# A change to a kernel

A Trainium2 kernel in raw Bass. Each change is traced through the code before it is run; then its result is given, and at the end why.

## The inputs

From the reference program:

~~~python
kernel_name = 'mk_flamingo_gated_d1_seqx_r2_1c6727'
~~~

The reference program's inputs, by name, type and shape:

~~~text
x: float32 [4, 1024, 512]
ctx_1024: float32 [4, 64, 512]
g_xattn: float32 [1]
g_ffn: float32 [1]
L0_xattn_w_q: float32 [512, 1024]
L0_xattn_w_k: float32 [512, 1024]
L0_xattn_w_v: float32 [512, 1024]
L0_xattn_w_o: float32 [1024, 512]
L0_ffn_w_gate: float32 [1536, 512]
L0_ffn_w_up: float32 [1536, 512]
L0_ffn_w_down: float32 [512, 1536]
~~~

## The kernel

This version passes the check below. Parts that the changes do not touch are left out, as marked.

~~~python
from contextlib import ExitStack
import concourse.bass as bass
from concourse import mybir
F32 = mybir.dt.float32
F32R = mybir.dt.float32r
I16 = mybir.dt.int16
U16 = mybir.dt.uint16
ALU = mybir.AluOpType
ACT = mybir.ActivationFunctionType
X = mybir.AxisListType.X
RMAX = bass.bass_isa.ReduceOp.max
P = 128
B, S, H = 4, 1024, 512
CK = 64
HEADS, HD = 16, 64
INNER = HEADS * HD
I = 1536
TOK = B * S
KT = H // P
PAIRS = HEADS // 2
IT = I // P
QT = TOK // P
BQ = S // P
FT = TOK // 512
BLK = 32
NBLK = 512 // BLK
LN_EPS = 1e-5
TINY = 1e-12
QMAX = 32767.0
SIG_ONE = 65536.0
SCALE = HD ** -0.5
LEAD = {}
def at(sem, base, n):
    assert n + LEAD[sem.name] >= 1, (sem.name, n)
    return sem, base + (n + LEAD[sem.name])
def head_starts(pool, sems):
    for s in sems:
        if LEAD[s.name]:
            pool.sem_inc(s, LEAD[s.name])
def flamingo_block(nc, x, ctx, g_xattn, g_ffn, w_q, w_k, w_v, w_o, w_gate, w_up, w_down, out):
# ... lines 41 to 43 left out
    wsc = [[nc.dram_tensor(f"w{n}_{part}", (P, IT * 512), F32).ap() for part in ("hi", "lo")]
           for n in ("gate", "up", "down")]
    x1_d = nc.dram_tensor("x1_d", (TOK, H), F32).ap()
    xn_d = nc.dram_tensor("xn_d", (TOK, H), F32).ap()
    x_d = [nc.dram_tensor(f"xs{part}_d", (FT, P, KT * 512), F32).ap() for part in ("h", "l")]
    gate_d = nc.dram_tensor("gate_d", (QT, P, IT * P), F32).ap()
    up_d = nc.dram_tensor("up_d", (QT, P, IT * P), F32).ap()
# ... lines 51 to 53 left out
    with ExitStack() as top:
        phase_sems = []
        def sb(scope, name, shape, dt):
            return scope.enter_context(nc.sbuf_tensor(name, shape, dt))
        def pb(scope, name, n=512):
            return scope.enter_context(nc.psum_tensor(name, [P, n], F32))
        def sem(name, lead=0):
            s = nc.alloc_semaphore(name=name)
            LEAD[s.name] = lead
            phase_sems.append(s)
            return s
        def lasting(name):
            s = nc.alloc_semaphore(name=name)
            LEAD[s.name] = 0
            return s
        def release_sems():
            nc.clear_and_free_semaphores(phase_sems)
            nc.all_engine_barrier()
            phase_sems.clear()
# ... lines 73 to 88 left out
        with ExitStack() as ff:
            W = [sb(ff, f"W{part}", [P, IT, 512], F32R) for part in ("h", "l")]
            w_in = [[sem(f"w_{n}_in{c}") for c in range(4)] for n in ("gate", "up", "down")]
            x_pair = [[sb(ff, f"xp{part}{n}", [P, KT, 512], F32R) for part in ("h", "l")] for n in range(2)]
            first_u = [sem(f"x_u_in{n}") for n in range(2)]
            load_w = [lambda eng, c, d=d, s=s: load_weights(eng, W, d, s, c) for d, s in zip(wsc, w_in)]
# ... lines 95 to 100 left out
ROUNDS = 4
def load_weights(eng, W, d, w_in, c):
    for part, src in zip(W, d):
        eng.dma_start(part[:, 3 * c:3 * c + 3, :].bitcast(F32),
                      src.rearrange("p (i k) -> p i k", k=512)[:, 3 * c:3 * c + 3, :]).then_inc(w_in[c], 16)
class Jobs:
    def __init__(self, mk, ph, tag, R, NJ, bank):
        nc, sb, pb, sem, _ = mk
        self.R, self.NJ = R, NJ
# ... lines 110 to 117 left out
        self.bank = bank
# ... lines 119 to 124 left out
def blocks(ap):
    return ap.rearrange("p (b k) -> p b k", k=BLK)
def spread(ap):
    return ap.unsqueeze(2).to_broadcast([P, NBLK, BLK])
def job_load(sp, J, i, q, src):
    sp.wait_ge(*at(J.deq_done, J.R * i, q - J.NJ + 1))
    sp.sem_inc(J.apart, 1)
    sp.dma_start(J.w[q % J.NJ][:, :], src).then_inc(J.loaded[q % J.NJ], 16)
def job_scale(dve, J, i, q):
    n = q % J.NJ
    dve.wait_ge(*at(J.loaded[n], 16 * (J.R // J.NJ) * i, 16 * (q // J.NJ + 1)))
    dve.tensor_reduce(J.mx[:, n, :], blocks(J.w[n][:, :]), X, ALU.max, apply_absolute_value=True).then_inc(J.max_done, 1)
    dve.wait_ge(*at(J.max_done, J.R * i, q + 1))
    dve.tensor_scalar(J.s[:, n, :], J.mx[:, n, :], 1.0 / 7.0, TINY, ALU.mult, ALU.max).then_inc(J.scale_done, 1)
    dve.wait_ge(*at(J.scale_done, J.R * i, q + 1))
    dve.reciprocal(J.inv[:, n, :], J.s[:, n, :]).then_inc(J.inv_done, 1)
def job_divide(pool, J, i, q):
    n = q % J.NJ
    pool.wait_ge(*at(J.inv_done, J.R * i, q + 1))
    pool.tensor_tensor(blocks(J.w[n][:, :]), blocks(J.w[n][:, :]), spread(J.inv[:, n, :]), ALU.mult).then_inc(J.div_done, 1)
def job_integer(dve, J, i, q):
    n = q % J.NJ
    dve.wait_ge(*at(J.div_done, J.R * i, q + 1))
    dve.tensor_scalar(J.q[n][:, :], J.w[n][:, :], 1.0, None, ALU.mult).then_inc(J.int_done, 1)
    dve.wait_ge(*at(J.int_done, J.R * i, q + 1))
    dve.wait_ge(*at(J.turned, J.R * i, q - J.NJ + 1))
    dve.tensor_tensor(blocks(J.d[n][:, :]), blocks(J.q[n][:, :]), spread(J.s[:, n, :]), ALU.mult).then_inc(J.deq_done, 1)
def job_turn(pe, J, i, q, ident):
    n, m = q % J.NJ, q % len(J.bank)
    pe.wait_ge(*at(J.lo_done, J.R * i, q - len(J.bank) + 1))
    pe.wait_ge(*at(J.deq_done, J.R * i, q + 1))
    for kt in range(4):
        mm = pe.transpose(J.bank[m][:, kt * P:(kt + 1) * P], J.d[n][:, kt * P:(kt + 1) * P], ident[:, :])
    mm.then_inc(J.turned, 1)
def job_hi(act, J, i, q):
    n, m = q % J.NJ, q % len(J.bank)
    act.wait_ge(*at(J.stored[n], 32 * (J.R // J.NJ) * i, 32 * (q // J.NJ)))
    act.wait_ge(*at(J.turned, J.R * i, q + 1))
    act.activation(J.hi[n][:, :], J.bank[m][:, :], ACT.Copy).then_inc(J.hi_done, 1)
def job_lo(dve, J, i, q):
    n, m = q % J.NJ, q % len(J.bank)
    dve.wait_ge(*at(J.stored[n], 32 * (J.R // J.NJ) * i, 32 * (q // J.NJ)))
    dve.wait_ge(*at(J.hi_done, J.R * i, q + 1))
    dve.tensor_tensor(J.lo[n][:, :], J.bank[m][:, :], J.hi[n][:, :].bitcast(F32), ALU.subtract).then_inc(J.lo_done, 1)
def job_store(sp, J, i, q, dsts):
    n = q % J.NJ
    sp.wait_ge(*at(J.lo_done, J.R * i, q + 1))
    for part, dst in zip((J.hi[n], J.lo[n]), dsts):
        src = part[:, :].bitcast(F32)
        if len(dst.shape) == 3:
            src = src.rearrange("p (i h) -> p i h", h=P)
        sp.dma_start(dst, src).then_inc(J.stored[n], 16)
def by_input(w, r, c):
    return [d[:, bass.ds(r * (3 * 512) + c * 512, 512)] for d in w]
def diagonal(act, t, bd, b, done):
    for a in range(2):
        rows = slice(a * 64, a * 64 + 64)
        act.activation(bd[rows, :, a * 64:a * 64 + 64], t[rows, :, bass.ds(CK * b, CK)], ACT.Copy).then_inc(done, 1)
def front_phase(mk, xf, cf, weights, g_xattn, g_ffn, w_src, w_dst, x1_d, xn_d, ident, mask, half, xmx, cols):
# ... lines 184 to 186 left out
    with ExitStack() as ph:
# ... lines 188 to 198 left out
        pTh = sb(ph, "pTh", [P, INNER], F32R)
# ... lines 200 to 212 left out
        pT = pb(ph, "pT", 1024)
        pX = pb(ph, "pX")
        pO = pb(ph, "pO")
        JB = 4
        J = Jobs(mk, ph, "pj", JB, 2, [pX])
        with ExitStack() as early:
            wk = sb(early, "wk", [P, KT, INNER], F32)
            wv = sb(early, "wv", [P, KT, INNER], F32)
            wq = sb(early, "wq", [P, KT, INNER], F32)
            cx = sb(early, "cx", [P, 2, H], F32)
            cT = sb(early, "cT", [P, KT, B * CK], F32)
        Ah = sb(ph, "Ah", [P, KT, INNER], F32R)
        Al = sb(ph, "Al", [P, KT, INNER], F32R)
# ... lines 226 to 234 left out
        (stats_done, mean_done, eps_done, rstd_done, xn_done, xT_ps, xh_done, xl_done,
         s_ps, max_done, sub_done, exp_done, sum_done, rec_done, prob_done,
         o_ps, x1_done, stats2_done, mean2_done, eps2_done, rstd2_done, x2_done, x2max_done) = (sem(n, 8) for n in
            """stats mean eps rstd xn xT_ps xh xl s_ps max sub exp sum rec prob
               o_ps x1 stats2 mean2 eps2 rstd2 x2 x2max""".split())
        pT_ps, pTh_done, pTl_done = (sem(n, 16) for n in ("pT_ps", "pTh", "pTl"))
        kbd_set, vbd_set = sem("kbd_set"), sem("vbd_set")
        apart_p = sem("apart_p")
        masked, apart, sx_red, sx_spread, sx_scale = (sem(n) for n in ("masked", "apart", "sx_red", "sx_spread", "sx_scale"))
        ch_ps, ch_hi, ch_lo = sem("ch_ps"), sem("ch_hi"), sem("ch_lo", 2)
# ... lines 245 to 247 left out
        NCH = 16
        HC = INNER // 2
        def schedule(eng, step):
            for k in range(-2, 3):
                step(0, k, lambda j: j >= 0, False)
            with eng.Fori(0, B - 1) as b:
                for k in range(3, BQ + 3):
                    step(b, k, lambda j: True, True)
            for k in range(3, BQ + 3):
                step(B - 1, k, lambda j: j < BQ, False)
        def matrices(k, have):
            if k in (0, 1):
                return k, 0
            if k in (BQ, BQ + 1) and have(k):
                return k - BQ, 1
            return None, 0
        def job_at(k, jobs, delay):
            q = k - 3 - delay
            return q if jobs and 0 <= q < JB else None
        def job_src(b, q):
            q, b = q % JB, b + q // JB
            return w_src[q][bass.ds(b % 3, 1), :, :].rearrange("a p k -> (a p) k")
        def job_dst(b, q):
            return [d[:, bass.ds(q * (3 * 512) + b * 512, 512)] for d in w_dst]
        halves = [slice(h * 512, h * 512 + 512) for h in range(2)]
        def part(s, b, j, h):
            return at(s, 2 * BQ * b, 2 * j + h + 1)
        def tile(s, b, j):
            return at(s, BQ * b, j + 1)
        @block.sync
        def _(sp):
            def load(w, d, s, r):
                sp.dma_start(w[:, :, r * HC:(r + 1) * HC],
                             d.rearrange("(t p) n -> p t n", p=P)[:, :, r * HC:(r + 1) * HC]).then_inc(s[r], 16)
            def load_x(j):
                sp.dma_start(xin[j][:, :], xf[j * P:(j + 1) * P, :]).then_inc(x_in[j], 16)
# ... lines 284 to 298 left out
            def step(b, k, have, jobs):
# ... lines 300 to 308 left out
                q = job_at(k, jobs, 2)
                if q is not None:
                    job_store(sp, J, b, q, job_dst(b, q))
                q = job_at(k, jobs, 1)
                if q is not None:
                    job_load(sp, J, b, q + J.NJ, job_src(b, q + J.NJ))
            schedule(sp, step)
# ... lines 316 to 321 left out
        def _(pool):
# ... lines 323 to 334 left out
            def rstd(b, j, mv_, rs_, mean_s, eps_s, rstd_s, used):
                n = j % 2
                pool.wait_ge(*tile(mean_s, b, j))
                pool.wait_ge(*tile(used, b, j - 2))
                pool.tensor_tensor(rs_[:, n, 0:1], mv_[:, n, 1:2], half[:, 1:2], ALU.add).then_inc(eps_s, 1)
                pool.wait_ge(*at(eps_s, 2 * BQ * b, 2 * j + 1))
                pool.tensor_tensor(rs_[:, n, 1:2], rs_[:, n, 0:1], half[:, 0:1], ALU.pow).then_inc(eps_s, 1)
                pool.wait_ge(*at(eps_s, 2 * BQ * b, 2 * j + 2))
                pool.sem_inc(apart_p, 1)
                pool.tensor_scalar(rs_[:, n, 2:3], mv_[:, n, 0:1], rs_[:, n, 1:2], -1.0, ALU.mult, ALU.mult).then_inc(rstd_s, 1)
            def step(b, k, have, jobs):
# ... lines 346 to 355 left out
                q = job_at(k, jobs, 0)
                if q is not None:
                    job_divide(pool, J, b, q)
            schedule(pool, step)
        @block.scalar
        def _(act):
            act.dma_start(RAW_X, g_xattn.unsqueeze(0).to_broadcast([P, 1])).then_inc(g_in, 16)
            act.dma_start(RAW_F, g_ffn.unsqueeze(0).to_broadcast([P, 1])).then_inc(g_in, 16)
            def normal(b, j, to, src, mv_, rs_, done):
                n = j % 2
                act.activation(to[n][:, :], src[:, :], ACT.Identity, bias=rs_[:, n, 2:3], scale=rs_[:, n, 1:2]).then_inc(done, 1)
            def step(b, k, have, jobs):
                which, ahead = matrices(k, have)
                if k == 5 and have(BQ):
                    diagonal(act, kT, kbd, b + 1, kbd_set)
                    diagonal(act, vT, vbd, b + 1, vbd_set)
                if have(k - 2):
                    j = k - 2
                    act.wait_ge(*tile(o_ps, b, j - 1))
                    for h, cs in enumerate(halves):
                        act.wait_ge(*part(pT_ps, b, j, h))
                        act.activation(pTh[:, cs], pT[:, cs], ACT.Copy).then_inc(pTh_done, 1)
                q = job_at(k, jobs, 2)
                if q is not None:
                    job_hi(act, J, b, q)
                def exponentials():
                    if have(k - 1):
                        j = k - 1
                        act.wait_ge(*tile(sub_done, b, j))
                        act.activation(pr[j % 2][:, :], pr[j % 2][:, :], ACT.Exp).then_inc(exp_done, 1)
                def high():
                    if have(k + 1):
                        j = k + 1
                        act.wait_ge(*tile(xT_ps, b, j))
                        act.wait_ge(*tile(s_ps, b, j - 2))
                        act.activation(xh[j % 2][:, :], pX[:, :], ACT.Copy).then_inc(xh_done, 1)
                def normals():
                    if have(k - 3):
                        j = k - 3
                        act.wait_ge(*tile(rstd2_done, b, j))
                        act.wait_ge(*at(x2_out[j % 2], 8 * BQ * b, 16 * (j // 2)))
                        act.wait_ge(*tile(x2max_done, b, j - 2))
                        normal(b, j, x2, x1[j % 2], mv2, rs2, x2_done)
                    if have(k + 2) and k + 2 >= 2:
                        j = k + 2
                        act.wait_ge(*tile(rstd_done, b, j))
                        act.wait_ge(*tile(xT_ps, b, j - 2))
                        normal(b, j, xn, xin[j % BQ], mv, rs, xn_done)
                if which != 0:
                    exponentials()
                    high()
                for n in range(8) if which is not None else ():
                    if which == 0 and n == 2:
                        exponentials()
                    act.wait_ge(*at(ch_ps, NCH * b, NCH * ahead + 8 * which + n + 1))
                    if which == 0:
                        act.activation(Ah[:, n // 2, (n % 2) * 512:(n % 2 + 1) * 512], pT[:, (n % 2) * 512:(n % 2 + 1) * 512],
                                       ACT.Copy, scale=SCALE).then_inc(ch_hi, 1)
                    else:
                        act.activation(Vh[:, n, :], pT[:, (n % 2) * 512:(n % 2 + 1) * 512], ACT.Copy).then_inc(ch_hi, 1)
                if which == 0:
                    high()
                normals()
            def copied(dst, src, ready, count, done):
                act.wait_ge(ready, count)
                act.activation(dst.rearrange("p a b -> p (a b)"), src, ACT.Copy).then_inc(done, 1)
# ... lines 422 to 443 left out
        def _(dve):
            def chunk_low(b, ahead, which, n):
                dve.wait_ge(*at(ch_hi, NCH * b, NCH * ahead + 8 * which + n + 1))
                bank = pT[:, (n % 2) * 512:(n % 2 + 1) * 512]
                if which == 0:
                    cs = slice((n % 2) * 512, (n % 2 + 1) * 512)
                    dve.scalar_tensor_tensor(out=Al[:, n // 2, cs], in0=bank, scalar=SCALE, in1=Ah[:, n // 2, cs].bitcast(F32),
                                             op0=ALU.mult, op1=ALU.subtract).then_inc(ch_lo, 1)
                else:
                    dve.tensor_tensor(Vl[:, n, :], bank, Vh[:, n, :].bitcast(F32), ALU.subtract).then_inc(ch_lo, 1)
            def scores_down(b, j):
                n = j % 2
                s3 = pS[n][:, :].rearrange("p (h c) -> p h c", c=CK)
                p3 = pr[n][:, :].rearrange("p (h c) -> p h c", c=CK)
                dve.wait_ge(*tile(s_ps, b, j))
                dve.wait_ge(*part(pT_ps, b, j - 2, 1))
                src = s3
                if j % BQ == 0:
                    dve.tensor_tensor(p3, s3, mask[:, :].unsqueeze(1).to_broadcast([P, HEADS, CK]), ALU.add).then_inc(masked, 1)
                    dve.wait_ge(masked, b + (j // BQ + 1))
                    src = p3
                dve.tensor_reduce(smx[:, n, :], src, X, ALU.max).then_inc(max_done, 1)
                dve.wait_ge(*tile(max_done, b, j))
                dve.tensor_tensor(p3, src, smx[:, n, :].unsqueeze(2).to_broadcast([P, HEADS, CK]), ALU.subtract).then_inc(sub_done, 1)
            def statistics(b, j):
                n = j % 2
                dve.wait_ge(*at(x_in[j % BQ], 16 * b, 16 * (j // BQ + 1)))
                dve.wait_ge(*tile(mean_done, b, j - 2))
                dve.bn_stats(st[:, n, :], xin[j % BQ][:, :]).then_inc(stats_done, 1)
                dve.wait_ge(*tile(stats_done, b, j))
                dve.wait_ge(*tile(xn_done, b, j - 2))
                dve.sem_inc(apart, 1)
                dve.bn_aggr(mv[:, n, :], st[:, n, :]).then_inc(mean_done, 1)
            def residual(b, j):
                n = j % 2
                dve.wait_ge(*tile(o_ps, b, j))
                dve.wait_ge(*at(x1_out[n], 8 * BQ * b, 16 * (j // 2)))
                dve.wait_ge(*tile(x2_done, b, j - 2))
                dve.scalar_tensor_tensor(out=x1[n][:, :], in0=pO[:, :], scalar=TG_X, in1=xin[j % BQ][:, :],
                                         op0=ALU.mult, op1=ALU.add).then_inc(x1_done, 1)
                dve.wait_ge(*tile(x1_done, b, j))
                dve.bn_stats(st2[:, n, :], x1[n][:, :]).then_inc(stats2_done, 1)
                dve.wait_ge(*tile(stats2_done, b, j))
                dve.sem_inc(apart, 1)
                dve.bn_aggr(mv2[:, n, :], st2[:, n, :]).then_inc(mean2_done, 1)
            def sums(b, j):
                n = j % 2
                dve.wait_ge(*tile(exp_done, b, j))
                dve.tensor_reduce(ssum[:, n, :], pr[n][:, :].rearrange("p (h c) -> p h c", c=CK), X, ALU.add).then_inc(sum_done, 1)
                dve.wait_ge(*tile(sum_done, b, j))
                dve.wait_ge(*tile(prob_done, b, j - 2))
                dve.reciprocal(srec[:, n, :], ssum[:, n, :]).then_inc(rec_done, 1)
            def largest(b, j):
                dve.wait_ge(*tile(x2_done, b, j))
                dve.tensor_reduce(xmx[:, bass.ds(BQ * b + j, 1)], x2[j % 2][:, :], X, ALU.max,
                                  apply_absolute_value=True).then_inc(x2max_done, 1)
            def step(b, k, have, jobs):
                which, ahead = matrices(k, have)
                chunks = [lambda n=n: chunk_low(b, ahead, which, n) for n in range(8)] if which is not None else []
                def some(n):
                    for _ in range(min(n, len(chunks))):
                        chunks.pop(0)()
                if have(k - 2):
                    j = k - 2
                    for h, cs in enumerate(halves):
                        dve.wait_ge(*part(pTh_done, b, j, h))
                        dve.tensor_tensor(pTl[:, cs], pT[:, cs], pTh[:, cs].bitcast(F32), ALU.subtract).then_inc(pTl_done, 1)
                q = job_at(k, jobs, 2)
                if q is not None:
                    job_lo(dve, J, b, q)
                early = which is not None or not have(BQ)
                if early and have(k - 3):
                    residual(b, k - 3)
                if have(k - 1):
                    scores_down(b, k - 1)
                if not early and have(k - 3):
                    residual(b, k - 3)
                q = job_at(k, jobs, 1)
                if q is not None:
                    job_integer(dve, J, b, q)
                if which == 0:
                    some(2)
                if have(k + 2) and k + 2 >= 2:
                    statistics(b, k + 2)
                some(2 if which == 0 else 1)
                q = job_at(k, jobs, 0)
                if q is not None:
                    job_scale(dve, J, b, q)
                if have(k - 1):
                    sums(b, k - 1)
                some(2 if which == 0 else 3)
                if which == 0:
                    some(8)
                if have(k + 1):
                    j = k + 1
                    dve.wait_ge(*tile(xh_done, b, j))
                    dve.wait_ge(*tile(s_ps, b, j - 2))
                    dve.tensor_tensor(xl[j % 2][:, :], pX[:, :], xh[j % 2][:, :].bitcast(F32), ALU.subtract).then_inc(xl_done, 1)
                some(2)
                if have(k - 3):
                    largest(b, k - 3)
                some(8)
            for j in range(2):
                statistics(0, j)
            schedule(dve, step)
            dve.wait_ge(*at(x2max_done, 0, QT))
            dve.tensor_reduce(T0, xmx[:, :], X, ALU.max).then_inc(sx_red, 1)
            dve.wait_ge(sx_spread, 1)
            dve.tensor_reduce(T1, pX[:, 0:P], X, ALU.max).then_inc(sx_scale, 1)
            dve.wait_ge(sx_scale, 1)
            dve.tensor_scalar(S_X, T1, 1.0 / QMAX, TINY, ALU.mult, ALU.max).then_inc(sx_scale, 1)
            dve.wait_ge(sx_scale, 2)
            dve.reciprocal(INV_X, S_X).then_inc(sx_scale, 1)
            dve.wait_ge(sx_scale, 3)
        @block.tensor
        def _(pe):
            def chunk(b, ahead, which, n):
                pe.wait_ge(*at(ch_lo, NCH * b, NCH * ahead + 8 * which + n - 1))
                bank = pT[:, (n % 2) * 512:(n % 2 + 1) * 512]
                if which == 0:
                    if n == 0:
                        pe.wait_ge(kbd_set, 2 * b + 2 * ahead + 2)
                    for q in range(4):
                        pair = (n % 2) * 4 + q
                        mm = pe.matmul(bank[:, q * P:(q + 1) * P], wqT[:, pair, (n // 2) * P:(n // 2 + 1) * P],
                                       kbd[:, pair, :], start=True, stop=True)
                else:
                    if n == 0:
                        pe.wait_ge(vbd_set, 2 * b + 2 * ahead + 2)
                        pe.wait_ge(wo_in, 16)
                    mm = pe.matmul(bank, vbd[:, n, :], wo[:, n, :], start=True, stop=True)
                mm.then_inc(ch_ps, 1)
            def values(b, k, have):
                which, ahead = matrices(k, have)
                j = k - 2
                if have(j):
                    pe.wait_ge(*tile(x1_done, b, j - 1))
                for p in range(PAIRS):
                    cs = slice(p * P, (p + 1) * P)
                    if have(j):
                        if p % 4 == 0:
                            pe.wait_ge(*part(pTl_done, b, j, p // 4))
                        for ps_, vs in ((pTh, Vh), (pTh, Vl), (pTl, Vh)):
                            mm = pe.matmul(pO[:, :], ps_[:, cs], vs[:, p, :],
                                           start=(p == 0 and ps_ is pTh and vs is Vh),
                                           stop=(p == PAIRS - 1 and ps_ is pTl))
                        if p == PAIRS - 1:
                            mm.then_inc(o_ps, 1)
                    if which is not None:
                        chunk(b, ahead, which, p)
            def scores(b, k):
                pe.wait_ge(*tile(xl_done, b, k))
                pe.wait_ge(*tile(sub_done, b, k - 2))
                for kt in range(KT):
                    cs = slice(kt * P, (kt + 1) * P)
                    if k % BQ == 0:
                        pe.wait_ge(*at(ch_lo, NCH * b, NCH * (k // BQ) + 2 * kt + 2))
                    for xs, As in ((xh, Ah), (xh, Al), (xl, Ah)):
                        for hf in range(2):
                            mm = pe.matmul(pS[k % 2][:, hf * 512:(hf + 1) * 512], xs[k % 2][:, cs],
                                           As[:, kt, hf * 512:(hf + 1) * 512],
                                           start=(kt == 0 and xs is xh and As is Ah),
                                           stop=(kt == KT - 1 and xs is xl))
                mm.then_inc(s_ps, 1)
            def step(b, k, have, jobs):
                which, ahead = matrices(k, have)
                if have(k - 2):
                    j = k - 2
                    pe.wait_ge(*tile(prob_done, b, j))
                    pe.wait_ge(*part(pTl_done, b, j - 1, 1))
                    for p in range(PAIRS):
                        if k % BQ == 2 and p % 4 == 0:
                            pe.wait_ge(*at(ch_lo, NCH * b, NCH * (k // BQ) + NCH - 1 + p // 4))
                        mm = pe.transpose(pT[:, p * P:(p + 1) * P], pr[j % 2][:, p * P:(p + 1) * P], ident[:, :])
                        if p % 4 == 3:
                            mm.then_inc(pT_ps, 1)
                def turn_x():
                    if have(k + 1):
                        j = k + 1
                        pe.wait_ge(*tile(xn_done, b, j))
                        pe.wait_ge(*tile(xl_done, b, j - 1))
                        q = job_at(k, jobs, 2)
                        if q is not None:
                            pe.wait_ge(*at(J.lo_done, JB * b, q + 1))
                        for kt in range(KT):
                            mm = pe.transpose(pX[:, kt * P:(kt + 1) * P], xn[j % 2][:, kt * P:(kt + 1) * P], ident[:, :])
                        mm.then_inc(xT_ps, 1)
                if which != 0:
                    if have(k) and k >= 0:
                        scores(b, k)
                    turn_x()
                values(b, k, have)
                if which == 0:
                    turn_x()
                    scores(b, k)
                q = job_at(k, jobs, 1)
                if q is not None:
                    pe.wait_ge(*tile(xl_done, b, k + 1))
                    job_turn(pe, J, b, q, ident)
            pe.wait_ge(id_set, 1)
            pe.wait_ge(ctx_in, 16)
            for kt in range(KT):
                for t in range(2):
                    mm = pe.transpose(pw[kt // 2][:, (kt % 2) * 256 + t * P:(kt % 2) * 256 + (t + 1) * P],
                                      cx[:, t, kt * P:(kt + 1) * P], ident[:, :])
# ... lines 649 to 651 left out
            def project(w, r, s_in, ready, s_ps):
                pe.wait_ge(s_in[r // 2], 16)
                for s, n in ready:
                    pe.wait_ge(s, n)
                for a in range(2):
                    for kt in range(KT):
                        mm = pe.matmul((pk, pv)[r % 2][:, a * 256:(a + 1) * 256], w[:, kt, (2 * r + a) * P:(2 * r + a + 1) * P],
                                       cT[:, kt, :], start=(kt == 0), stop=(kt == KT - 1))
                mm.then_inc(s_ps, 1)
# ... lines 661 to 675 left out
def gate_phase(mk, xn_d, x_d, x_pair, gate_d, wsc, w_src, W, w_in, load_w, ident, S_X, INV_X, GPOS, GNEG):
    nc, sb, pb, sem, sems = mk
    with ExitStack() as ph:
        Wh, Wl = W
        xh, xl = ([pair[part] for pair in x_pair] for part in range(2))
        xr = [sb(ph, f"xr{n}", [P, 4, H], F32) for n in range(2)]
        xq = [sb(ph, f"gxq{n}", [P, KT, 512], I16) for n in range(2)]
        gmx = sb(ph, "gmx", [P, 2, FT * IT], F32)
        NS = 4
        stage = [sb(ph, f"gst{n}", [P, 512], F32) for n in range(NS)]
        JR = 6
        NJ = 3
        J = Jobs(mk, ph, "gj", JR, NJ, [pb(ph, "gjbank")])
# ... lines 689 to 698 left out
        def job_src(i, q):
            r = i + q // JR
            q = q % JR
            if isinstance(r, int):
                return w_src[1 + q // 3][r, q % 3, :, :]
            return w_src[1 + q // 3][bass.ds(r, 1), q % 3, :, :].rearrange("a p k -> (a p) k")
        def job_dst(i, q):
            if q < 3:
                return by_input(wsc[1], i, q)
            return [d.rearrange("p (i h) -> p i h", h=H)[:, 4 * (q - 3):4 * (q - 3) + 4, bass.ds(i * P, P)] for d in wsc[2]]
        def rows(T):
            return xn_d[bass.ds(T * 512, 512), :].rearrange("(q p) d -> p q d", p=P)
        def traffic(sp, i, last=False):
            for t in range(2):
                if not last:
                    sp.wait_ge(*at(xl_done, 2 * KT * i, KT * t + KT))
                    for part, dst in zip((xh[t], xl[t]), x_d):
                        sp.dma_start(dst[bass.ds(2 * i + t, 1), :, :].rearrange("a p k -> (a p) k"),
                                     part[:, :, :].bitcast(F32).rearrange("p k n -> p (k n)")).then_inc(x_out[t], 16)
                for it in range(IT):
                    m = IT * t + it
# ... lines 720 to 722 left out
                    sp.dma_start(dst.rearrange("a p k -> (a p) k"), stage[n][:, :]).then_inc(st_out[n], 16)
                    if last and t == 1 and it in (2, 5, 8):
                        c = it // 3
                        for n in range(NJ):
                            sp.wait_ge(*at(J.stored[n], 0, 32 * (2 * c + 1)))
                        load_w[1](sp, c)
                    if it == 6 and not last:
                        src = rows((2 * i + (t + 3)) % FT)
                        sp.wait_ge(*at(xT_ps, 2 * KT * i, KT * t + 2 * KT))
                        sp.dma_start(xr[(t + 1) % 2][:, :, :], src).then_inc(xr_in[(t + 1) % 2], 16)
                    if it in (2, 6, 10) and not (last and 3 * t + it // 4 + 2 >= JR):
                        q = 3 * t + it // 4
                        job_load(sp, J, i, q + 2, job_src(i, q + 2))
# ... lines 736 to 762 left out
        def _(act):
            def parts(i, T):
                n = T % 2
                for kt in range(KT):
                    act.wait_ge(*at(xT_ps, 2 * KT * i, KT * T + kt + 1))
                    if T:
                        act.wait_ge(*at(xl_done, 2 * KT * i, KT * (T - 2) + kt + 1))
                    act.activation(xq[n][:, kt, :], pX[kt][:, :], ACT.Copy, scale=INV_X).then_inc(xq_done, 1)
            def high(i, T, kt):
                act.wait_ge(*at(xq_done, 2 * KT * i, KT * T + kt + 1))
                act.wait_ge(*at(x_out[T % 2], 32 * i, 32 * (T // 2)))
                act.activation(xh[T % 2][:, kt, :], xq[T % 2][:, kt, :], ACT.Copy).then_inc(xh_done, 1)
# ... lines 775 to 777 left out
            def evictions(i, last=False):
                for t in range(2):
                    for it in range(IT):
# ... lines 781 to 785 left out
                        act.activation(stage[n][:, :], pG[m % 3][:, :], ACT.Copy, scale=S_X).then_inc(g_sb, 1)
                        if it == 4 and not (last and t):
                            parts(i, t + 1)
                        if it in range(5, 5 + KT) and not (last and t):
                            high(i, t + 1, it - 5)
                        if it in (3, 7, 11):
# ... lines 792 to 796 left out
        def _(dve):
            def low(i, T, kt):
                n = T % 2
                dve.wait_ge(*at(xh_done, 2 * KT * i, KT * T + kt + 1))
                dve.tensor_tensor(xl[n][:, kt, :], xq[n][:, kt, :], xh[n][:, kt, :].bitcast(F32), ALU.subtract).then_inc(xl_done, 1)
            for kt in range(KT):
                low(0, 0, kt)
            def extremes(i, last=False):
                for t in range(2):
                    for it in range(IT):
# ... lines 807 to 809 left out
                        dve.tensor_reduce(gmx[:, 0, bass.ds(2 * IT * i + m, 1)], stage[m % NS][:, :], X, ALU.max).then_inc(g_pos, 1)
                        if it in range(6, 6 + KT) and not (last and t):
                            low(i, t + 1, it - 6)
                        q = 3 * t + it // 4
# ... lines 814 to 828 left out
        def _(pool):
            head_starts(pool, sems)
            with pool.Fori(0, FT // 2) as i:
                for q in range(JR):
                    job_divide(pool, J, i, q)
        @block.tensor
        def _(pe):
            def transposes(i, T):
                n = T % 2
                pe.wait_ge(*at(xr_in[n], 16 * i, 16 * (T // 2 + 1)))
                for kt in range(KT):
                    if T:
                        pe.wait_ge(*at(xq_done, 2 * KT * i, KT * (T - 1) + kt + 1))
                    for q in range(4):
                        mm = pe.transpose(pX[kt][:, q * P:(q + 1) * P], xr[n][:, q, kt * P:(kt + 1) * P], ident[:, :])
                    mm.then_inc(xT_ps, 1)
            def gates(i, last=False):
                for t in range(2):
                    for it in range(IT):
# ... lines 848 to 853 left out
                        else:
                            ready = None
                        product(pe, pG[m % 3], Wh, Wl, xh[t], xl[t], it, ready).then_inc(g_ps, 1)
                        if it == 3 and not (last and t):
                            transposes(i, t + 1)
                        if it % 4 == 3:
# ... lines 860 to 864 left out
def product(pe, ps, Wh, Wl, xh, xl, it, ready):
    for kt in range(KT):
        if ready:
            ready(kt)
        for Ws, xs in ((Wh, xh), (Wh, xl), (Wl, xh)):
            mm = pe.matmul(ps[:, :], Ws[:, it, kt * P:(kt + 1) * P], xs[:, kt, :],
                           start=(kt == 0 and Ws is Wh and xs is xh), stop=(kt == KT - 1 and Ws is Wl))
    return mm
def everywhere(pe, ps, column, ident):
    return pe.transpose(ps, column.to_broadcast([P, P]), ident[:, :])
def up_phase(mk, x_d, x_pair, first_u, gate_d, up_d, W, w_in, load_w, ident, nq, umx, fmx, sci, scu, S_X, cols, tmp):
    nc, sb, pb, sem, sems = mk
    GPOS, GNEG, A2, AMAX, S_G, INV_G, S_F2, C_F, S_U, INV_U = cols
    GMAX = A2[:, 0:1]
    T0, T1, T2, T3, T4 = tmp
    with ExitStack() as ph:
        Wh, Wl = W
        NS = 3
        stage = [sb(ph, f"ust{n}", [P, 512], F32) for n in range(NS)]
        NG, NM = 3, 2
        gb = [sb(ph, f"gb{n}", [P, I], F32) for n in range(NG)]
        mb = [sb(ph, f"mb{n}", [P, I], U16) for n in range(NM)]
        NU = 6
        pU = [pb(ph, f"pU{n}") for n in range(NU)]
        pR = pb(ph, "upR")
        ORDER = [FT - 2, FT - 1, *range(FT - 2)]
        HT = FT // 2
# ... lines 892 to 899 left out
        SPREAD_AT = IT * HT + 5
        TAIL = FT * IT - SPREAD_AT - 2
        def slot_of(k):
            return k * IT * HT // QT if k < QT else SPREAD_AT + 1 + (k - QT) * TAIL // QT
        slot = {(m // IT, m % IT): [k for k in range(2 * QT) if slot_of(k) == m] for m in range(FT * IT)}
        def m_by_pool(k):
            return k >= QT and k % 4 == 3
        due = {(m // IT, m % IT): [k for k in range(2 * QT) if slot_of(k) == m - 1 - m_by_pool(k)] for m in range(FT * IT)}
        def freed(eng, k):
            by = m_by_pool(k)
            eng.wait_ge(pm_done if by else m_done, len([q for q in range(k + 1) if m_by_pool(q) == by]))
        @block.sync
        def _(sp):
# ... lines 913 to 915 left out
            for j, T in enumerate(ORDER):
                for it in range(IT):
# ... lines 918 to 920 left out
                    sp.dma_start(up_d[4 * T + it // 3, :, (it % 3) * 512:(it % 3 + 1) * 512], stage[n][:, :]).then_inc(st_out[n], 16)
                    if it < KT and 1 <= j < FT - 1:
                        for part, src in zip(x_pair[(j + 1) % 2], x_d):
                            sp.dma_start(part[:, it, :].bitcast(F32),
                                         src[ORDER[j + 1], :, it * 512:(it + 1) * 512]).then_inc(xp_in[(j + 1) % 2], 16)
                    for k in due[j, it]:
                        if k + NG < QT:
                            freed(sp, k)
                            sp.dma_start(gb[k % NG][:, :], gate_d[k + NG, :, :]).then_inc(g_in[k % NG], 16)
                    if j == FT - 1 and it in (2, 5, 8):
                        load_w[2](sp, it // 3)
                    if j == FT - 1 and it in (0, 4):
                        part = it // 4
                        for n in range(NS):
                            sp.wait_ge(st_out[n], 16 * (IT // NS))
                        sp.dma_start(x_pair[0][part][:, :, :].bitcast(F32).rearrange("p k n -> p (k n)")[:, 0:I],
                                     up_d[4 * ORDER[0] + part, :, :]).then_inc(first_u[part], 16)
            for n in range(NS):
                sp.wait_ge(st_out[n], 16 * FT * IT // NS)
# ... lines 940 to 955 left out
            def sigmoid(k):
                if k >= QT:
                    freed(act, k - NG)
                else:
                    act.wait_ge(n_done, k + 1)
                act.activation(gb[k % NG][:, :], nq[:, k % QT, :], ACT.Sigmoid, scale=S_G).then_inc(sig_done, 1)
# ... lines 962 to 975 left out
        def _(dve):
            seq = [0]
            def link(ins):
                seq[0] += 1
                ins.then_inc(link_s, 1)
                dve.wait_ge(link_s, seq[0])
            def sigmoid_int(k):
                if m_by_pool(k):
                    return
                dve.wait_ge(sig_done, k + 1)
                if k >= NM:
                    dve.wait_ge(f_done, k - NM + 1)
                dve.tensor_scalar(mb[k % NM][:, :], gb[k % NG][:, :], SIG_ONE, None, ALU.mult).then_inc(m_done, 1)
            def lowest(k):
                freed(dve, k)
                dve.sem_inc(apart_v, 1)
                dve.tensor_tensor_reduce(out=mb[k % NM][:, :], in0=nq[:, k, :], in1=mb[k % NM][:, :],
                                         scale=-1.0, scalar=fmx[:, k % NG:k % NG + 1], op0=ALU.mult, op1=ALU.max,
                                         accum_out=fmx[:, k % NG:k % NG + 1]).then_inc(f_done, 1)
            def gated(k):
                freed(dve, k)
                dve.scalar_tensor_tensor(out=nq[:, k - QT, :], in0=nq[:, k - QT, :], scalar=C_F, in1=mb[k % NM][:, :],
                                         op0=ALU.mult, op1=ALU.mult).then_inc(f_done, 1)
            def scale_of_f():
# ... lines 1000 to 1005 left out
                link(dve.tensor_tensor(T2, T4, T1, ALU.max))
                link(dve.tensor_scalar(T3, S_G, 1.0 / SIG_ONE, None, ALU.mult))
                link(dve.tensor_tensor(T4, T2, T3, ALU.mult))
                link(dve.tensor_scalar(S_F2, T4, 1.0 / QMAX, TINY, ALU.mult, ALU.max))
# ... lines 1010 to 1017 left out
            dve.wait_ge(fmx_set, 1)
            dve.tensor_scalar(sci[:, 0:1], GMAX, INV_G, None, ALU.mult).then_inc(pos_n, 1)
            dve.wait_ge(pos_sig, 1)
            dve.tensor_scalar(scu[:, 0:1], T3, SIG_ONE, None, ALU.mult).then_inc(pos_m, 1)
            for j in range(FT):
                for it in range(IT):
# ... lines 1024 to 1046 left out
        def _(pe):
            def ups(i, t):
                if not isinstance(i, int) or i:
                    pe.wait_ge(*at(xp_in[t], 16 * 2 * KT * i, 0))
                for it in range(IT):
                    if it % 3 == 0:
                        pe.wait_ge(w_in[it // 3], 32)
                    m = IT * t + it
                    pe.wait_ge(*at(u_sb, 2 * IT * i, m - NU + 1))
                    product(pe, pU[m % NU], Wh, Wl, x_pair[t][0], x_pair[t][1], it, None).then_inc(u_ps, 1)
                    if isinstance(i, int) and IT * (2 * i + t) + it == SPREAD_AT:
                        pe.wait_ge(red, 1)
                        everywhere(pe, pR[:, 0:P], T0, ident).then_inc(spread_s, 1)
# ... lines 1060 to 1070 left out
def down_phase(mk, x_pair, first_u, up_d, x1_d, of, W, w_in, load_w, ident, nq, pmx, cols, tmp):
# ... lines 1072 to 1074 left out
    with ExitStack() as dn:
        Wh, Wl = W
        flat = [[part[:, :, :].rearrange("p k n -> p (k n)") for part in pair] for pair in x_pair]
        ub = [sb(dn, f"dub{n}", [P, I], F32) for n in range(2)]
        ui = [sb(dn, f"dui{n}", [P, I], I16) for n in range(2)]
        u_in = [sem(f"d_u_in{n}") for n in range(2)]
        ui_done = sem("d_ui")
        def load_up(sp, g):
            sp.dma_start(ub[g % 2][:, :], up_d[g, :, :]).then_inc(u_in[g % 2], 16)
        def integers(act, g):
            act.wait_ge(u_in[g % 2], 16 * (g // 2 + 1))
            act.activation(ui[g % 2][:, :], ub[g % 2][:, :], ACT.Copy, scale=INV_U).then_inc(ui_done, 1)
        with ExitStack() as ph:
            ORDER = [*range(QT - 8, QT), *range(QT - 8)]
            xub = [*(flat[n][part].bitcast(F32)[:, 0:I] for n in range(2) for part in range(2)), ub[0][:, :], ub[1][:, :]]
            xui = [ui[0], ui[1], *(sb(ph, f"xui{n}", [P, I], I16) for n in range(2, 4))]
            fa = [sb(ph, f"xfa{n}", [P, I], I16) for n in range(2)]
            NB, NI, NF = len(xub), len(xui), len(fa)
# ... lines 1093 to 1097 left out
            def by_act(k):
                return k % 8 in (0, 2, 3, 5, 6)
            @block.sync
            def _(sp):
                for k, g in enumerate(ORDER):
                    if k < 2:
                        continue
                    if k >= NB:
                        sp.wait_ge(xui_done, k - NB + 1)
                    sp.dma_start(xub[k % NB], up_d[g, :, :]).then_inc(xu_in[k % NB], 16)
                for g in range(2):
                    sp.wait_ge(xui_done, [k for k in range(QT) if k % NB == 4 + g][-1] + 1)
                    load_up(sp, g)
                load_w(sp, 3)
# ... lines 1112 to 1126 left out
            def _(dve):
                seq = [0]
                def link(ins):
                    seq[0] += 1
                    ins.then_inc(link_s, 1)
                    dve.wait_ge(link_s, seq[0])
                dve.memset(pmx[:, :], 0.0).then_inc(pmx_set, 1)
                dve.wait_ge(pmx_set, 1)
                def largest(out, f, u, scale, column, done):
                    dve.sem_inc(apart, 1)
                    dve.tensor_tensor_reduce(out=out, in0=f, in1=u, scale=scale, scalar=column, op0=ALU.mult, op1=ALU.max,
                                             accum_out=column).then_inc(done, 1)
                for k, g in enumerate(ORDER):
# ... lines 1140 to 1146 left out
                    else:
                        halves = len([q for q in range(k + 1) if not by_act(q)])
                        if halves >= 2:
                            dve.wait_ge(half_done, halves - 1)
# ... lines 1151 to 1153 left out
                dve.wait_ge(p_done, QT)
                dve.wait_ge(half_done, len([k for k in range(QT) if not by_act(k)]))
                dve.tensor_reduce(T0, pmx[:, 0:3], X, ALU.max).then_inc(red, 1)
                link(dve.tensor_tensor(T2, S_F2, S_U, ALU.mult))
# ... lines 1158 to 1165 left out
            def _(pe):
                pe.wait_ge(red, 1)
                everywhere(pe, pR[:, 0:P], T0, ident).then_inc(spread_s, 1)
        with ExitStack() as ph:
            oq = [sb(ph, f"doq{n}", [P, I], I16) for n in range(2)]
            oh, ol = ([flat[n][part][:, 0:I] for n in range(2)] for part in range(2))
            xr = [flat[n][0].bitcast(F32)[:, I:I + H] for n in range(2)]
            yo = [sb(ph, f"dyo{n}", [P, H], F32) for n in range(2)]
# ... lines 1174 to 1179 left out
            def consumed(g):
                return 7 * (g // 4) + (g % 4 + 1 if g % 4 < 3 else 7)
            def finished(g):
                return 7 * (g // 4) + 3 + g % 4 + 1
            @block.gpsimd
            def _(pool):
                head_starts(pool, [y_done])
            @block.sync
            def _(sp):
                def load_x(g):
                    if g >= 2:
                        sp.wait_ge(*at(y_done, 0, g - 1))
                    sp.dma_start(xr[g % 2], x1_d[g * P:(g + 1) * P, :]).then_inc(x_in[g % 2], 16)
                def output(g):
                    sp.wait_ge(*at(y_done, 0, g + 1))
                    sp.dma_start(of[g * P:(g + 1) * P, :], yo[g % 2][:, :]).then_inc(y_out[g % 2], 16)
# ... lines 1196 to 1209 left out
            def pieces(g):
                return [(a * 512, (a + 1) * 512) for a in range(3)] if g == 0 else [(0, I)]
            @block.scalar
            def _(act):
                def high(g):
                    if g >= 2:
                        act.wait_ge(d_ps, consumed(g - 2))
                    for a, (lo, hi) in enumerate(pieces(g)):
                        act.wait_ge(o_done, g + 3 if g else a + 1)
                        act.activation(oh[g % 2][:, lo:hi], oq[g % 2][:, lo:hi], ACT.Copy).then_inc(oh_done, 1)
# ... lines 1220 to 1227 left out
                def finish(g):
                    n = g % 2
                    dve.wait_ge(d_ps, finished(g))
                    dve.wait_ge(x_in[n], 16 * (g // 2 + 1))
                    if g >= 2:
                        dve.wait_ge(y_out[n], 16 * (g // 2))
                    dve.scalar_tensor_tensor(out=yo[n][:, :], in0=pD[4 * (g // 4 % 2) + g % 4][:, :], scalar=C_OUT, in1=xr[n],
                                             op0=ALU.mult, op1=ALU.add).then_inc(y_done, 1)
                def quantize(g):
                    n = g % 2
                    dve.wait_ge(ui_done, g + 1)
                    if g >= 2:
                        dve.wait_ge(ol_done, 3 * (g - 1))
                    for lo, hi in pieces(g):
                        dve.scalar_tensor_tensor(out=oq[n][:, lo:hi], in0=nq[:, g, lo:hi], scalar=C_O,
                                                 in1=ui[n][:, lo:hi], op0=ALU.mult, op1=ALU.mult).then_inc(o_done, 1)
                def low(g):
                    n = g % 2
                    for a, (lo, hi) in enumerate(pieces(g)):
                        dve.wait_ge(oh_done, g + 3 if g else a + 1)
                        dve.tensor_tensor(ol[n][:, lo:hi], oq[n][:, lo:hi], oh[n][:, lo:hi].bitcast(F32),
                                          ALU.subtract).then_inc(ol_done, 1 if g == 0 else 3)
# ... lines 1250 to 1260 left out
            def _(pe):
                def matmuls(t, c, a, qs):
                    n, it = c % 2, 3 * c + a
                    for q in qs:
                        cs = slice(a * 512 + q * P, a * 512 + (q + 1) * P)
                        for os_, Ws in ((oh, Wh), (oh, Wl), (ol, Wh)):
                            mm = pe.matmul(pD[4 * t + q][:, :], os_[n][:, cs], Ws[:, it, :],
                                           start=(it == 0 and os_ is oh and Ws is Wh),
                                           stop=(it == IT - 1 and os_ is ol))
                    return mm
                with pe.Fori(0, FT // 2) as i:
# ... lines 1272 to 1286 left out
_INS = ["x", "ctx_1024", "g_xattn", "g_ffn", "L0_xattn_w_q", "L0_xattn_w_k", "L0_xattn_w_v", "L0_xattn_w_o",
        "L0_ffn_w_gate", "L0_ffn_w_up", "L0_ffn_w_down"]
def kernel(**inputs):
# ... lines 1290 to 1295 left out
    for name in _INS:
        a = _np.ascontiguousarray(inputs[name])
        arrays[f"in_{name}"] = a
        args.append(nc.dram_tensor(f"in_{name}", a.shape, _mybir.dt.from_np(a.dtype), kind="ExternalInput").ap())
    out = nc.dram_tensor("out_0", (B, S, H), F32, kind="ExternalOutput").ap()
# ... lines 1301 to 1304 left out
~~~

## The check

Each version is built for the chip and then run in the instruction-level simulator with its race detector on. The run must end, and the outputs must be finite and agree with the reference within bounds. A version can fail by a data race, a semaphore race, a deadlock, NaN or inf, wrong values, a read of memory that it has not written, or a refusal by the build. The simulator fills memory that was never written with NaN and refuses most reads of bytes that still belong to an earlier tile.

## Change 1, to the kernel above

~~~diff
--- before.py
+++ after.py
@@ -503,6 +503,8 @@
                 def some(n):
                     for _ in range(min(n, len(chunks))):
                         chunks.pop(0)()
+                if which == 0 and have(k - 3):
+                    residual(b, k - 3)
                 if have(k - 2):
                     j = k - 2
                     for h, cs in enumerate(halves):
@@ -512,7 +514,7 @@
                 if q is not None:
                     job_lo(dve, J, b, q)
                 early = which is not None or not have(BQ)
-                if early and have(k - 3):
+                if early and which != 0 and have(k - 3):
                     residual(b, k - 3)
                 if have(k - 1):
                     scores_down(b, k - 1)
@@ -521,6 +523,8 @@
                 q = job_at(k, jobs, 1)
                 if q is not None:
                     job_integer(dve, J, b, q)
+                if which is None and have(k - 1):
+                    sums(b, k - 1)
                 if which == 0:
                     some(2)
                 if have(k + 2) and k + 2 >= 2:
@@ -529,7 +533,7 @@
                 q = job_at(k, jobs, 0)
                 if q is not None:
                     job_scale(dve, J, b, q)
-                if have(k - 1):
+                if which is not None and have(k - 1):
                     sums(b, k - 1)
                 some(2 if which == 0 else 3)
                 if which == 0:
@@ -539,10 +543,9 @@
                     dve.wait_ge(*tile(xh_done, b, j))
                     dve.wait_ge(*tile(s_ps, b, j - 2))
                     dve.tensor_tensor(xl[j % 2][:, :], pX[:, :], xh[j % 2][:, :].bitcast(F32), ALU.subtract).then_inc(xl_done, 1)
-                some(2)
+                some(8)
                 if have(k - 3):
                     largest(b, k - 3)
-                some(8)
             for j in range(2):
                 statistics(0, j)
             schedule(dve, step)
@@ -590,6 +593,8 @@
                         if p == PAIRS - 1:
                             mm.then_inc(o_ps, 1)
                     if which is not None:
+                        if p == 1 and have(j):
+                            pe.wait_ge(*part(pTl_done, b, j, 1))
                         chunk(b, ahead, which, p)
             def scores(b, k):
                 pe.wait_ge(*tile(xl_done, b, k))
~~~

### Trace

1. The hunks, in order.
   - DVE `step`, top: for `which == 0`, `residual(b, k-3)` moves ahead of the two `pTl` subtractions. It touches pO, x1, st2, mv2, o_ps, x1_done, stats2, mean2.
   - The old `early` call of residual now also needs `which != 0`.
   - For `which is None`, `sums(b, k-1)` moves ahead of `statistics` and `job_scale`. It touches pr, ssum, srec, sum_done, rec_done.
   - The old place of sums is kept for `which is not None`.
   - `some(8)` replaces `some(2)`, ahead of `largest`, and the later `some(8)` goes. It touches pT, Vh, Vl, ch_lo.
   - PE `values`: at p == 1 there is an extra wait on pTl_done, half 1, before `chunk`.

2. When does the first hunk run? `matrices` gives 0 at k=0, where `have(-3)` is false, and at k=8 when `have(8)` holds, so in the Fori only, with residual(b,5). In the tail `have(8)` is `8 < 8`, so which is None, early is True and residual runs once at its old place. At k=9, which is 1 and the old place runs too. No tile is skipped or doubled.

3. Can residual(5) block at the head of step 8? It waits o_ps for tile 5, made in PE step 7 by `values`, which needs pTl(5) and x1_done(4), both from DVE step 7. PE step 7 also needs xl(7) (DVE step 6) and sub_done(5). x2_done(3) is from Act's normals of step 6. x1_out[1] must reach 32, the stores of tiles 1 and 3. The sync queue's lines for them are left out; both tiles' x1 exist since DVE step 6. The printed lines show no dependence on DVE work of step 8.

4. What did the old order protect? `values` waits `tile(x1_done, b, j - 1)`, here tile 5. Formerly that increment followed pTl(6), so it also meant that pT had been read. Now it comes first. Chunk n=0 writes pT[0:512]; at p=0 the line `pe.wait_ge(*part(pTl_done, b, j, p // 4))` covers half 0. Chunk n=1 writes pT[512:1024], while its own wait is on ch_lo for NCH+0, the preceding round's chunks only. Without more, PE could write the bank that DVE reads for pTl half 1.

5. The added wait is part(pTl_done,b,6,1), value 2*6+1+1=14 plus lead 16 and base 16b. It precedes chunk n=1. The DVE read of half 1 carries that increment, and Act's read of the half precedes it through pTh_done. The two halves are separate 2 KiB banks, so chunk 0 may write beside the half-1 read; the Trainium skill's PSUM page makes a collision a matter of one bank and quadrant. At k=9 (j=7) the same wait is merely redundant. In the prologue's chunk steps, k=0 and k=1, `have(j)` is false.

6. Does this wait close a cycle? pTl half 1 needs pTh half 1; Act needs o_ps(5) and pT_ps, and the transposes for j=6 were issued at the top of PE step 8, before `values`. DVE before it has only residual(5). All are upstream of chunk 1, so the wait is met.

7. Other users of the moved order: pO is rewritten only after x1_done(5), whose reader is that same instruction. pX in `turn_x` has its own lo_done wait. The pTl buffer is overwritten only after pTh_done(6), which follows o_ps(5), so values(5) has finished. mv2[1] is guarded by x2_done(3).

8. Sums early, middle trip k=5: sums(4) waits exp_done(4). Act's work before exponentials in step 5 is pTh(3) and job_hi(0); DVE already waited on pTh(3) for pTl, and on hi_done for job_lo. sub_done(4) comes from scores_down just above. So Act reaches the Exp.

9. The wait on prob_done(2): pTl(3) came after the transposes of tile 3, which wait prob_done for tile 3, so it holds already. Pool's step is partly left out, but pool must already deliver prob(3) before the statistics of DVE step 5, because pTl stands ahead of them in the old order too. At k=2, sums(1) waits for a head value. The reciprocal keeps its sum_done wait, needed since the automatic DRAIN after each DVE op gives no read-after-write safety.

10. Statistics and job_scale now come later. Their waits go with them, and rstd and job_divide wait on mean_done and inv_done themselves. Neither feeds exp_done(k-1).

11. The chunk hunk matters for which == 1 only, as which 0 has emptied its list. Counts are 1+3=4, then the last four together. Chunk 7 needs Act chunk 7, PE chunk 7 and ch_lo through chunk 5, all before it. largest(6) waits x2_done(6), from Act's normals after its eight chunks; those no longer depend on anything behind largest. This order has fewer dependences.

12. Weighing: no new operand or buffer appears. The riskiest new access is PE chunk 1 writing pT half 1 beside DVE's pTl read, closed by `pe.wait_ge(*part(pTl_done, b, j, 1))`. The residue is the unseen sync and pool steps. The forecast is that the version passes.

Verdict before the run: it passes the check (chance of passing: 90 in 100).

### Result

The version passed the check. It also gave the right result on a Trainium2 chip.

## Why change 1 passed

A near version failed with a data race:

~~~text
PsumBankConflict: PSUM bank conflict (core 0): PE WRITE(pT) and the earlier Activation READ(pT) both use PSUM bank 5, partitions 0-31, and nothing orders them: the earlier instruction is Activation instruction #94 and engine PE is only synchronized with Activation instructions through #93.
Prior Instruction I-1108 : ACT Activation wait:S[pT_ps]>=R[Activation_tmp_1105] out=[dt.float32r@pTh_set+512:[[1024, 128], [1, 512]]] in=[dt.float32@pT_set+512:[[1024, 128], [1, 512]], 0, 1, 0] func=ActivationFunctionType.Copy  update:S[pTh]++1
[cut]
~~~

From that version to this one:

~~~diff
--- before.py
+++ after.py
@@ -594,4 +594,6 @@
                             mm.then_inc(o_ps, 1)
                     if which is not None:
+                        if p == 1 and have(j):
+                            pe.wait_ge(*part(pTl_done, b, j, 1))
                         chunk(b, ahead, which, p)
             def scores(b, k):
~~~

The riskiest place is PE's `chunk` at n=1 in step 8, which writes `pT[:, 512:1024]`. Its own wait counts `ch_lo` only up to the preceding round's chunks. Before this change, `tile(x1_done, b, j - 1)` in `values` also covered the bank. DVE issued `residual` after both `pTl` subtractions, so x1_done for tile 5 implied that half 1 of pT had been read. With `residual(b, k - 3)` moved ahead for `which == 0`, that cover is gone. At p == 0, `part(pTl_done, b, j, p // 4)` covers half 0 only.

The line that holds is `pe.wait_ge(*part(pTl_done, b, j, 1))` at p == 1. It follows DVE's read of half 1, which itself waited on `pTh_done` for that half, so Act's read is ordered as well.

The near version lacks only these two lines. Its message names PE WRITE(pT) against Activation READ(pT), with output at `pTh_set+512` and increment `pTh`: the half-1 copy. PE was synchronized with Activation only through #93, and the copy is #94. The PE instruction id is cut; likely it is the n=1 chunk's first matmul. The message supplies the rule: PE and Activation accesses to one bank and the same partitions must be ordered.

The trace in hindsight. The forecast was right. Steps 4 and 5 decided it: they found the cover lost with the moved `residual` and the wait that replaces it. Recounted for j=6: 2*6+1+1=14, plus lead 16, base 16b.

Step 7 holds, though "whose reader is that same instruction" is loosely worded: the instruction that increments x1_done(5) is the one that reads pO.

Step 8 is false in "Act's work before exponentials in step 5 is pTh(3) and job_hi(0)": in the Fori, `if k == 5 and have(BQ)` also puts the two `diagonal` calls, four copies, at the head of that step. They wait on no semaphore, so its conclusion stands.

Step 11 is false in "no longer": the old order already ran chunks 0 to 5 (1+3+2) ahead of `largest`, and PE's chunk 7 needs ch_lo only through chunk 5, so Act's eight chunks did not depend on anything behind `largest` before either.

Step 4 named DVE's read as the one exposed; the message names Act's read of the same half, which step 5 covers through pTh_done.

Steps 3 and 9 rested partly on left-out sync and pool lines; the pass settles those doubts for the simulator, and the reported chip run gave the right result.

To carry over. When a block moves ahead of other reads on one engine, check whether another engine's wait on that block's semaphore also stood for those reads, and look for a wait, per PSUM bank, that replaces it before the next write.
